# A change to a kernel

A Trainium2 kernel in raw Bass. Each change is traced through the code before it is run; then its result is given, and at the end why.

## The inputs

From the reference program:

~~~python
kernel_name = 'mk_adj_preln_d1_adj_r2_5dbf74'
_drawn_inputs = setup_inputs
def setup_inputs(seed: int=0):
    np.random.seed(seed)
    _w = jnp.asarray
    def _rec_inputs():
        import jax
        import jax.numpy as jnp
        _gk = jax.random.key(seed)
        x = 7.22e-05 + 1 * jax.random.normal(jax.random.fold_in(_gk, 1), (32, 256, 256), jnp.float32)
        _a = jax.random.bernoulli(jax.random.fold_in(_gk, 2), 0.0625, (256, 256))
        _a = jnp.logical_or(_a, jnp.swapaxes(_a, -1, -2))
        _a = jnp.logical_or(_a, jnp.eye(256, dtype=bool))
        _af = _a.astype(jnp.float32)
        _af = _af * jax.random.uniform(jax.random.fold_in(_gk, 3), (256, 256), jnp.float32, 0.05, 0.00390622)
        adj = _af
        return (x, adj)
    x, adj = _rec_inputs()
    def _L0_gnn_setup():
        import jax, jax.numpy as jnp
        import numpy as np
        B, N, D, T = (64, 128, 256, 3)
        def _lin(v, W, b):
            return jnp.einsum('...i,oi->...o', v, W) + b
        key = jax.random.key(seed)
        ks = jax.random.split(key, 12)
        s2 = 1.0 / np.sqrt(2 * D)
        s1 = 1.0 / np.sqrt(D)
        return {'x': jax.random.normal(ks[0], (B, N, D), jnp.float32), 'in_mat': jax.random.uniform(ks[1], (N, N), jnp.float32) / N, 'out_mat': jax.random.uniform(ks[2], (N, N), jnp.float32) / N, 'w3_w': jax.random.normal(ks[3], (D, 2 * D), jnp.float32) * s2, 'w3_b': jnp.zeros((D,), jnp.float32), 'u3_w': jax.random.normal(ks[4], (D, D), jnp.float32) * s1, 'u3_b': jnp.zeros((D,), jnp.float32), 'w4_w': jax.random.normal(ks[5], (D, 2 * D), jnp.float32) * s2, 'w4_b': jnp.zeros((D,), jnp.float32), 'w5_w': jax.random.normal(ks[6], (D, 2 * D), jnp.float32) * s2, 'w5_b': jnp.zeros((D,), jnp.float32), 'u5_w': jax.random.normal(ks[7], (D, D), jnp.float32) * s1, 'u5_b': jnp.zeros((D,), jnp.float32)}
    _L0_gnn_all = _L0_gnn_setup()
    _L0_gnn_in = {k: v for k, v in _L0_gnn_all.items() if k in ('w3_w', 'w3_b', 'u3_w', 'u3_b', 'w4_w', 'w4_b', 'w5_w', 'w5_b', 'u5_w', 'u5_b')}
    del _L0_gnn_all
    return {'x': x, 'adj': adj, 'L0_gnn_w3_w': _L0_gnn_in['w3_w'], 'L0_gnn_w3_b': _L0_gnn_in['w3_b'], 'L0_gnn_u3_w': _L0_gnn_in['u3_w'], 'L0_gnn_u3_b': _L0_gnn_in['u3_b'], 'L0_gnn_w4_w': _L0_gnn_in['w4_w'], 'L0_gnn_w4_b': _L0_gnn_in['w4_b'], 'L0_gnn_w5_w': _L0_gnn_in['w5_w'], 'L0_gnn_w5_b': _L0_gnn_in['w5_b'], 'L0_gnn_u5_w': _L0_gnn_in['u5_w'], 'L0_gnn_u5_b': _L0_gnn_in['u5_b']}
def setup_inputs(seed=0):
    import zlib
    import numpy as np
    out = dict(_drawn_inputs(seed))
    spreads = {'L0_gnn_w3_b': (0.0, 0.417),
     'L0_gnn_u3_b': (0.0, 0.345),
     'L0_gnn_w4_b': (0.0, 0.8),
     'L0_gnn_w5_b': (0.0, 0.1),
     'L0_gnn_u5_b': (0.0, 0.1)}
    factors = {}
    for name, (base, spread) in spreads.items():
        noise = np.random.default_rng([zlib.crc32(name.encode()), seed]).standard_normal(out[name].shape)
        drawn = base * np.exp(spread * noise) if base else spread * noise
        out[name] = jnp.asarray(drawn.astype(out[name].dtype))
    for name, factor in factors.items():
        out[name] = (out[name] * factor).astype(out[name].dtype)
    return out
~~~

## The kernel

This version passes the check below. Parts that the changes do not touch are left out, as marked.

~~~python
from contextlib import ExitStack
import concourse.bass as bass
from concourse import mybir
F32 = mybir.dt.float32
F32R = mybir.dt.float32r
ALU = mybir.AluOpType
ACT = mybir.ActivationFunctionType
P = 128
EPS = 1e-5
STEPS = 3
STREAMS = 2
QD = 4
QP = 32
def gated_graph_network(nc, x, adj, w3_w, w3_b, u3_w, u3_b, w4_w, w4_b, w5_w, w5_b, u5_w, u5_b, out):
    B, N, D = x.shape
    KC = D // P
    NC = N // P
    GB = 2
    COLS = GB * N
    RC = GB * NC
    GROUPS = B // GB
    ROUNDS = GROUPS // STREAMS
    TPR = STEPS * STREAMS
    RUN = RC * KC * QP
    TURN = 16
    SPILL = 16 * QD
    assert KC == 2 and NC == 2 and COLS == 512 and GROUPS % STREAMS == 0 and STREAMS == 2 and RUN == 256
    x_groups = x.rearrange("(g b) (c p) d -> g p b c d", b=GB, p=P)
# ... lines 29 to 31 left out
    with ExitStack() as ctx:
        def sb(name, shape, dt=F32):
            return ctx.enter_context(nc.sbuf_tensor(name, shape, dt))
        def sem(name):
            return ctx.enter_context(nc.semaphore(name))
        def per_stream(name, shape, dt=F32):
            return [sb(f"{name}{s}", shape, dt) for s in range(STREAMS)]
        MATS = ("adj", "u3", "w4", "w3", "w5", "u5")
# ... lines 40 to 45 stand in the diff
        identity = sb("identity", [P, P])
        bias_cols = sb("bias_cols", [P, 5, KC])
        gate_bias = sb("gate_bias", [P, 4, KC])
        table_warm = sb("table_warm", [P, 1])
# ... lines 50 to 55 stand in the diff
        mean_var = per_stream("mean_var", [P, RC, 2])
        var_eps = per_stream("var_eps", [P, RC])
        inv_std = per_stream("inv_std", [P, RC])
        mean_scaled = per_stream("mean_scaled", [P, RC])
        shift = per_stream("shift", [P, RC])
        h0_rows = per_stream("h0_rows", [P, RC, D])
# ... lines 62 to 65 left out
        nat_hi = per_stream("nat_hi", [P, RC, D], F32R)
        nat_lo = per_stream("nat_lo", [P, RC, D], F32R)
        h_t = per_stream("h_t", [P, KC, COLS])
        state_hi = per_stream("state_hi", [P, KC, COLS], F32R)
        state_lo = per_stream("state_lo", [P, KC, COLS], F32R)
        shared = sb("shared", [P, KC, COLS])
        z_gate = sb("z_gate", [P, KC, COLS])
        not_z = sb("not_z", [P, KC, COLS])
        kept_h = sb("kept_h", [P, KC, COLS])
        agg_hi = sb("agg_hi", [P, KC, COLS], F32R)
        agg_lo = sb("agg_lo", [P, KC, COLS], F32R)
        r_gate = sb("r_gate", [P, KC, COLS])
        rh_hi = sb("rh_hi", [P, KC, COLS], F32R)
        rh_lo = sb("rh_lo", [P, KC, COLS], F32R)
        cand = sb("cand", [P, KC, COLS])
        def bank_pair(name):
            return [ctx.enter_context(nc.psum_tensor(f"{name}{c}", [P, 512], F32)) for c in range(2)]
        agg_ps = bank_pair("agg_ps")
        z_ps = bank_pair("z_ps")
        r_ps = bank_pair("r_ps")
        cand_ps = bank_pair("cand_ps")
# ... lines 87 to 92 stand in the diff
        blank_set = sem("blank_set")
        identity_set = sem("identity_set")
        folded_sum = sem("folded_sum")
        mat_turned = sem("mat_turned")
# ... lines 97 to 102 stand in the diff
        ln_scale_done = sem("ln_scale_done")
        h0_done = sem("h0_done")
        h0_turned = sem("h0_turned")
        h0_t_saved = sem("h0_t_saved")
        h0_blocks_done = sem("h0_blocks_done")
        h0_landed = sem("h0_landed")
        out_done = sem("out_done")
        shared_mm = sem("shared_mm")
        agg_mm = sem("agg_mm")
        z_mm = sem("z_mm")
        r_mm = sem("r_mm")
        cand_mm = sem("cand_mm")
        turned_mm = sem("turned_mm")
        shared_saved = sem("shared_saved")
        agg_hi_done = sem("agg_hi_done")
        agg_lo_done = sem("agg_lo_done")
        z_done = sem("z_done")
        r_pre_done = sem("r_pre_done")
        r_done = sem("r_done")
        rh_done = sem("rh_done")
        rh_hi_done = sem("rh_hi_done")
        rh_lo_done = sem("rh_lo_done")
        cand_done = sem("cand_done")
        kept_done = sem("kept_done")
        z_cand_done = sem("z_cand_done")
# ... lines 128 to 132 left out
        state_hi_done = sem("state_hi_done")
        state_lo_done = sem("state_lo_done")
        nat_hi_done = sem("nat_hi_done")
        nat_lo_done = sem("nat_lo_done")
        def count(q, c):
            return 2 * q + (c + 1)
# ... lines 139 to 145 stand in the diff
                    slot(TPR * i + j, j, i, False, True)
            for j in range(STREAMS, TPR):
                slot(TPR * (ROUNDS - 1) + j, j, ROUNDS - 1, False, False)
        LAST = TPR * ROUNDS - 1
# ... lines 150 to 156 stand in the diff
            return h0_t[s][:].rearrange("p m (r k i) -> p k r m i", r=RC, k=KC)[:, c]
        def landed_rows(b):
            return h_rows[:].rearrange("p a (r f) -> p r a f", r=RC)[:, NC * b:NC * (b + 1)]
        def in_order(ap):
            return ap.rearrange("p r (a f) -> p r a f", a=QD)
        block = ctx.enter_context(nc.Block())
        @block.sync
        def _(sp):
            def load_x(g, s):
                sp.dma_start(x_in[s][:].rearrange("p (b c) d -> p b c d", b=GB),
                             x_groups[g]).then_inc(x_loaded[s], 16)
            def load_mat(m):
# ... lines 169 to 182 stand in the diff
                    sp.dma_start(h_scratch[:, :, a].rearrange("m i e -> i m e"),
                                 h_blocks[QP * a:QP * (a + 1)]).then_inc(h_spilled, 16)
                sp.wait_ge(h_spilled, SPILL * (p + 1))
                sp.dma_start(h_rows[:].rearrange("p a e -> p (a e)"),
                             h_scratch.rearrange("m i a e -> (m i) (a e)")).then_inc(h_landed, 16)
            def turn_first(u, s):
                sp.wait_ge(h0_blocks_done, KC * u)
                for m in range(QD):
                    sp.dma_start(h0_scratch[:, :, m].rearrange("a i e -> i a e"),
                                 h0_blocks[QP * m:QP * (m + 1)]).then_inc(h0_spilled, 16)
                sp.wait_ge(h0_spilled, SPILL * u)
                sp.dma_start(h0_t[s][:].rearrange("p m e -> p (m e)"),
# ... lines 195 to 200 stand in the diff
                sp.dma_start(x_out[s][:].rearrange("p (b c) d -> p b c d", b=GB),
                             x_groups[u]).then_inc(residual_loaded[s], 16)
            def store(u, s):
                sp.wait_ge(out_done, 2 * u + 2)
                sp.dma_start(out_groups[u], x_out[s][:].rearrange("p (b c) d -> p b c d", b=GB)
                             ).then_inc(stored[s], 16)
            def slot(q, j, i, first, more):
                back, back_t = place(j - 1)
                last_step = back_t == STEPS - 1
                if j == 2 and more:
                    for s in range(STREAMS):
# ... lines 212 to 225 stand in the diff
                sp.dma_start(out_groups[GROUPS - 1][:, b], x_out[1][:, NC * b:NC * (b + 1)]
                             ).then_inc(stored[1], 16)
            sp.wait_ge(stored[0], 16 * ROUNDS + 16)
            sp.wait_ge(stored[1], 16 * ROUNDS + 32)
        @block.gpsimd
        def _(pool):
            nc.gpsimd.memset(identity[:], 0.0).then_inc(consts_set, 1)
            nc.gpsimd.memset(eps_tile[:], EPS).then_inc(consts_set, 1)
            nc.gpsimd.memset(minus_half[:], -0.5).then_inc(consts_set, 1)
            nc.gpsimd.memset(minus_one[:], -1.0).then_inc(consts_set, 1)
# ... lines 236 to 265 stand in the diff
                ins.then_inc(h0_done, 1)
            def first_rows_hi(u, s):
                act.wait_ge(h0_done, u + 1)
                for b in range(GB):
                    part = slice(NC * b, NC * (b + 1))
                    nc.scalar.activation(nat_hi[s][:, part], h0_rows[s][:, part], ACT.Copy).then_inc(nat_hi_done, 1)
            def first_state_hi(s):
                for c in range(KC):
                    nc.scalar.activation(by_quadrant(state_hi[s][:, c]), first_state(s, c),
                                         ACT.Copy).then_inc(state_hi_done, 1)
            def update_cand(p):
                for c in range(KC):
# ... lines 278 to 318 stand in the diff
                    act.wait_ge(h_landed, TURN * q)
# ... lines 320 to 348 stand in the diff
        def _(dve):
            nc.vector.memset(table_warm[:], 0.0).then_inc(blank_set, 1)
            def layernorm_stats(s, loads):
                dve.wait_ge(x_loaded[s], 16 * loads)
                for rc in range(RC):
                    ins = nc.vector.bn_stats(stats[s][:, rc], x_in[s][:, rc])
                ins.then_inc(stats_done, 1)
            def layernorm_mean_var(s):
                for rc in range(RC):
                    ins = nc.vector.bn_aggr(mean_var[s][:, rc], stats[s][:, rc])
                ins.then_inc(mean_var_done, 1)
            def first_blocks(u, s):
                dve.wait_ge(h0_done, u + 1)
                for k in range(KC):
                    nc.vector.transpose(h0_blocks[:].rearrange("p a (r k i) -> p k r a i", r=RC, k=KC)[:, k],
                                        h0_rows[s][:].rearrange("p r (a j k) -> p k r a j", a=QD, k=KC)[:, k]
                                        ).then_inc(h0_blocks_done, 1)
            def first_rows_lo(q, s):
                for b in range(GB):
                    dve.wait_ge(nat_hi_done, count(q, b))
                    part = slice(NC * b, NC * (b + 1))
                    nc.vector.tensor_tensor(nat_lo[s][:, part], h0_rows[s][:, part],
                                            nat_hi[s][:, part].bitcast(F32), ALU.subtract).then_inc(nat_lo_done, 1)
            def first_state_lo(q, s):
                for c in range(KC):
                    dve.wait_ge(state_hi_done, count(q, c))
                    nc.vector.tensor_tensor(by_quadrant(state_lo[s][:, c]), first_state(s, c),
                                            by_quadrant(state_hi[s][:, c].bitcast(F32)),
                                            ALU.subtract).then_inc(state_lo_done, 1)
            def update(p, s):
                for c in range(KC):
                    dve.wait_ge(cand_done, count(p, c))
                    nc.vector.tensor_tensor(cand[:, c], z_gate[:, c], cand[:, c], ALU.mult).then_inc(z_cand_done, 1)
                    dve.wait_ge(kept_done, count(p, c))
                    dve.wait_ge(z_cand_done, count(p, c))
                    nc.vector.tensor_tensor(h_t[s][:, c], kept_h[:, c], cand[:, c], ALU.add).then_inc(h_done, 1)
            def blocks_of_h(p, s):
                for c in range(KC):
# ... lines 387 to 429 stand in the diff
                    first_rows_lo(q + 1, back)
                if not last_step:
                    for b in range(GB):
                        dve.wait_ge(nat_hi_done, count(q + 1, b))
# ... lines 434 to 443 stand in the diff
                    for b in range(GB):
                        mine = in_order(x_out[back][:, NC * b:NC * (b + 1)])
# ... lines 446 to 486 stand in the diff
            for b in range(GB):
                dve.wait_ge(turned_mm, b + 1)
                mine = x_out[1][:, NC * b:NC * (b + 1)].rearrange("p c (f k) -> p c k f", k=KC)
                nc.vector.tensor_tensor(mine, agg_ps[b][:].rearrange("p (c k f) -> p c k f", c=NC, k=KC), mine,
                                        ALU.add).then_inc(out_done, 1)
        @block.tensor
        def _(pe):
# ... lines 494 to 507 left out
            def waits(signal, q, o):
                return lambda k: pe.wait_ge(signal, count(q, k)) if o == 0 else None
            def wait_whole(signal, q, o):
                return lambda k: pe.wait_ge(signal, whole(q)) if o == 0 and k == 0 else None
            def aggregate(q, s):
                for d in range(KC):
                    cols_d = slice(P * d, P * (d + 1))
                    for b in range(GB):
# ... lines 516 to 522 left out
                        for c in range(NC):
                            rc = NC * b + c
                            mm = pe.matmul(dst, nat_lo[s][:, rc, cols_d], hi["adj"][:, c], start=False,
                                           stop=c == NC - 1)
                    mm.then_inc(agg_mm, 1)
            def close_cand(p):
# ... lines 529 to 567 stand in the diff
                    pe.wait_ge(folded_sum, folded.index(m) + 1)
                else:
                    pe.wait_ge(mat_loaded[m], 16)
                for k in range(2):
                    for o in range(2):
                        if m in on_state:
                            part = rows[m][:, o, 0:D].rearrange("p (f c) -> p c f", c=KC)[:, k]
                        else:
                            part = rows[m][:, o, P * k:P * (k + 1)]
# ... lines 577 to 595 stand in the diff
                pe.wait_ge(h_done, count(LAST, k))
                for b in range(GB):
                    for c in range(NC):
                        at = D * c + P * k
                        mm = pe.transpose(agg_ps[b][:, at:at + P],
                                          h_t[STREAMS - 1][:, k, N * b + P * c:N * b + P * (c + 1)], identity[:])
                    if k == KC - 1:
                        mm.then_inc(turned_mm, 1)
# ... lines 604 to 620 left out
~~~

## The check

Each version is built for the chip and then run in the instruction-level simulator with its race detector on. The run must end, and the outputs must be finite and agree with the reference within bounds. A version can fail by a data race, a semaphore race, a deadlock, NaN or inf, wrong values, a read of memory that it has not written, or a refusal by the build. The simulator fills memory that was never written with NaN and refuses most reads of bytes that still belong to an earlier tile.

## Change 1, to the kernel above

~~~diff
--- before.py
+++ after.py
@@ -40,6 +40,7 @@
         sources = {"adj": adj, "u3": u3_w, "w3": w3_w, "w4": w4_w, "w5": w5_w, "u5": u5_w}
         folded = ("w4", "w3", "w5")
         on_state = ("u3", "u5")
+        WARM_TURNS = 12
         rows = {m: sb(f"rows_{m}", [P, 2, sources[m].shape[1]]) for m in MATS}
         hi = {m: sb(f"{m}_hi", [P, 2, 256], F32R) for m in MATS}
         lo = {m: sb(f"{m}_lo", [P, 2, 256], F32R) for m in MATS}
@@ -50,6 +51,7 @@
         eps_tile = sb("eps_tile", [P, RC])
         minus_half = sb("minus_half", [P, RC])
         minus_one = sb("minus_one", [P, RC])
+        centred = sb("centred", [P, RC, D])
         x_in = per_stream("x_in", [P, RC, D])
         x_out = per_stream("x_out", [P, RC, D])
         stats = per_stream("stats", [P, RC, 6])
@@ -87,6 +89,7 @@
         mat_loaded = {m: sem(f"{m}_loaded") for m in MATS}
         bias_loaded = sem("bias_loaded")
         x_loaded = [sem(f"x_loaded{s}") for s in range(STREAMS)]
+        first_x_loaded = [sem(f"first_x_loaded{b}") for b in range(GB)]
         residual_loaded = [sem(f"residual_loaded{s}") for s in range(STREAMS)]
         stored = [sem(f"stored{s}") for s in range(STREAMS)]
         consts_set = sem("consts_set")
@@ -97,6 +100,13 @@
         mat_hi_set = sem("mat_hi_set")
         mat_lo_set = sem("mat_lo_set")
         bias_set = sem("bias_set")
+        first_stats_done = sem("first_stats_done")
+        first_mean_var_done = sem("first_mean_var_done")
+        first_var_eps_done = sem("first_var_eps_done")
+        first_inv_std_done = sem("first_inv_std_done")
+        first_scale_done = sem("first_scale_done")
+        first_nat_hi_done = sem("first_nat_hi_done")
+        centred_done = sem("centred_done")
         stats_done = sem("stats_done")
         mean_var_done = sem("mean_var_done")
         ln_chain = sem("ln_chain")
@@ -139,7 +149,6 @@
         def whole(q):
             return q + 1
         def run_slots(slot, engine):
-            slot(0, 0, -1, True, True)
             slot(1, 1, 0, False, True)
             with nc.Fori(0, ROUNDS - 1, engines=(engine.engine,), hint_back_edge=True) as i:
                 for j in range(STREAMS, TPR + STREAMS):
@@ -150,7 +159,7 @@
         def place(j):
             return j % STREAMS, (j // STREAMS) % STEPS
         def prep_bank(n):
-            return (*z_ps, *r_ps, *cand_ps)[n]
+            return (*z_ps, *r_ps, *agg_ps)[n]
         def by_quadrant(ap):
             return ap.rearrange("p (r m i) -> p r m i", r=RC, m=QD)
         def first_state(s, c):
@@ -169,14 +178,13 @@
                 sp.dma_start(rows[m][:], sources[m].rearrange("(p c) k -> p c k", c=2)).then_inc(mat_loaded[m], 16)
             for s in range(STREAMS):
                 sp.sem_inc(stored[s], 16)
-            load_x(0, 0)
-            load_mat("u3")
+            for b in range(GB):
+                sp.dma_start(x_in[0][:, NC * b:NC * (b + 1)], x_groups[0][:, b]).then_inc(first_x_loaded[b], 16)
+            load_mat("w4")
+            load_x(1, 1)
             load_mat("w3")
             for n, b in enumerate((w3_b, u3_b, w4_b, w5_b, u5_b)):
                 sp.dma_start(bias_cols[:, n], b.rearrange("(p c) -> p c", c=KC)).then_inc(bias_loaded, 16)
-            load_x(1, 1)
-            load_mat("w5")
-            load_mat("u5")
             def turn_rows(p):
                 sp.wait_ge(h_blocks_done, count(p, KC - 1))
                 for a in range(QD):
@@ -195,6 +203,7 @@
                              h0_scratch.rearrange("a i m e -> (a i) (m e)")).then_inc(h0_landed, 16)
             def refill(u, s):
                 sp.wait_ge(h0_done, u - 1)
+                sp.wait_ge(nat_hi_done, GB)
                 load_x(u, s)
             def load_residual(u, s, i):
                 sp.wait_ge(stored[s], 16 * i + 16)
@@ -212,14 +221,12 @@
                         refill(STREAMS * i + (STREAMS + s), s)
                 if j in (3, 4):
                     load_residual(STREAMS * i + (j - 3), j - 3, i)
-                if not first:
-                    turn_rows(q - 1)
+                turn_rows(q - 1)
                 if j in (4, 5) and more:
                     turn_first(STREAMS * i + (STREAMS + j - 4), j - 4)
-                if first:
-                    turn_first(1, 1)
-                if last_step and not first:
+                if last_step:
                     store(STREAMS * i + back, back)
+            turn_first(1, 1)
             run_slots(slot, sp)
             for b in range(GB):
                 sp.wait_ge(out_done, 2 * (GROUPS - 1) + b + 1)
@@ -236,30 +243,52 @@
             pool.wait_ge(consts_set, 4)
             nc.gpsimd.affine_select(out=identity[:], in_=identity[:], compare_op=ALU.not_equal, fill=1.0,
                                     base=0, pattern=[[-1, P]], channel_multiplier=1).then_inc(identity_set, 1)
-            def ln_scale(u, s):
-                pool.wait_ge(mean_var_done, u + 1)
+            def fold(m):
+                pool.wait_ge(mat_loaded[m], 16)
+                nc.gpsimd.tensor_tensor(rows[m][:, :, 0:D], rows[m][:, :, 0:D], rows[m][:, :, D:2 * D],
+                                        ALU.add).then_inc(folded_sum, 1)
+            def sum_biases():
+                pool.wait_ge(bias_loaded, 80)
+                for gate, (a, b) in enumerate(((0, 1), (2, 1), (3, 4))):
+                    nc.gpsimd.tensor_tensor(gate_bias[:, gate], bias_cols[:, a], bias_cols[:, b],
+                                            ALU.add).then_inc(bias_set, 1)
+                pool.wait_ge(bias_set, 3)
+                nc.gpsimd.tensor_tensor(gate_bias[:, 3], gate_bias[:, 0], minus_one[:, 0:KC],
+                                        ALU.mult).then_inc(bias_set, 1)
+            def ln_scale(n, s):
+                pool.wait_ge(mean_var_done, n + 1)
                 nc.gpsimd.tensor_tensor(var_eps[s][:], mean_var[s][:, :, 1], eps_tile[:], ALU.add).then_inc(ln_chain, 1)
-                pool.wait_ge(ln_chain, 3 * u + 1)
+                pool.wait_ge(ln_chain, 3 * n + 1)
                 nc.gpsimd.tensor_tensor(inv_std[s][:], var_eps[s][:], minus_half[:], ALU.pow).then_inc(ln_chain, 1)
-                pool.wait_ge(ln_chain, 3 * u + 2)
+                pool.wait_ge(ln_chain, 3 * n + 2)
                 nc.gpsimd.tensor_tensor(mean_scaled[s][:], mean_var[s][:, :, 0], inv_std[s][:],
                                         ALU.mult).then_inc(ln_chain, 1)
-                pool.wait_ge(ln_chain, 3 * u + 3)
+                pool.wait_ge(ln_chain, 3 * n + 3)
                 nc.gpsimd.tensor_tensor(shift[s][:], mean_scaled[s][:], minus_one[:],
                                         ALU.mult).then_inc(ln_scale_done, 1)
-            for s in range(STREAMS):
-                ln_scale(s, s)
-            with pool.Fori(1, ROUNDS) as i:
+            def first_inv_std(n, s, part):
+                pool.wait_ge(first_var_eps_done, n)
+                span = slice(part[0], part[-1] + 1)
+                nc.gpsimd.tensor_tensor(inv_std[s][:, span], var_eps[s][:, span], minus_half[:, span],
+                                        ALU.pow).then_inc(first_inv_std_done, 1)
+            for b in range(GB):
+                first_inv_std(b + 1, 0, range(NC * b, NC * (b + 1)))
+            for m in folded:
+                fold(m)
+            first_inv_std(GB + 1, 1, range(RC))
+            sum_biases()
+            with pool.Fori(0, ROUNDS - 1) as i:
                 for s in range(STREAMS):
                     ln_scale(STREAMS * i + s, s)
         @block.scalar
         def _(act):
             act.dma_start(rows["adj"][:], adj.rearrange("(c p) k -> p c k", p=P)).then_inc(mat_loaded["adj"], 16)
-            act.dma_start(rows["w4"][:], w4_w.rearrange("(p c) k -> p c k", c=2)).then_inc(mat_loaded["w4"], 16)
+            act.dma_start(rows["u3"][:], u3_w.rearrange("(p c) k -> p c k", c=2)).then_inc(mat_loaded["u3"], 16)
             act.wait_ge(blank_set, 1)
             nc.scalar.activation(table_warm[:], table_warm[:], ACT.Sigmoid)
-            def normalise(u, s):
-                act.wait_ge(ln_scale_done, u + 1)
+            act.dma_start(rows["w5"][:], w5_w.rearrange("(p c) k -> p c k", c=2)).then_inc(mat_loaded["w5"], 16)
+            act.dma_start(rows["u5"][:], u5_w.rearrange("(p c) k -> p c k", c=2)).then_inc(mat_loaded["u5"], 16)
+            def normalise(s):
                 for rc in range(RC):
                     ins = nc.scalar.activation(h0_rows[s][:, rc], x_in[s][:, rc], ACT.Relu,
                                                bias=shift[s][:, rc:rc + 1], scale=inv_std[s][:, rc:rc + 1])
@@ -278,41 +307,43 @@
                     act.wait_ge(cand_mm, count(p, c))
                     nc.scalar.activation(cand[:, c], cand_ps[c][:], ACT.Tanh,
                                          bias=gate_bias[:, 2, c:c + 1]).then_inc(cand_done, 1)
+            def save_agg_hi(q):
+                for c in range(KC):
+                    act.wait_ge(agg_mm, count(q, c))
+                    nc.scalar.activation(agg_hi[:, c], agg_ps[c][:], ACT.Copy).then_inc(agg_hi_done, 1)
+            def save_shared(q):
+                for c in range(KC):
+                    act.wait_ge(shared_mm, count(q, c))
+                    nc.scalar.activation(shared[:, c], z_ps[c][:], ACT.Copy).then_inc(shared_saved, 1)
+            def reset(q):
+                for c in range(KC):
+                    act.wait_ge(r_pre_done, count(q, c))
+                    nc.scalar.activation(r_gate[:, c], r_gate[:, c], ACT.Sigmoid,
+                                         bias=gate_bias[:, 1, c:c + 1]).then_inc(r_done, 1)
+                for c in range(KC):
+                    act.wait_ge(rh_done, count(q, c))
+                    nc.scalar.activation(rh_hi[:, c], r_gate[:, c], ACT.Copy).then_inc(rh_hi_done, 1)
+            def z_sigmoids(q, c):
+                act.wait_ge(z_mm, count(q, c))
+                nc.scalar.activation(z_gate[:, c], z_ps[c][:], ACT.Sigmoid, bias=gate_bias[:, 0, c:c + 1])
+                nc.scalar.activation(not_z[:, c], z_ps[c][:], ACT.Sigmoid, scale=-1.0,
+                                     bias=gate_bias[:, 3, c:c + 1]).then_inc(z_done, 1)
             def slot(q, j, i, first, more):
                 s, t = place(j)
                 back, back_t = place(j - 1)
                 last_step = back_t == STEPS - 1
                 u_next = STREAMS * i + (STREAMS + back)
-                if not first:
-                    update_cand(q - 1)
-                for c in range(KC):
-                    act.wait_ge(agg_mm, count(q, c))
-                    nc.scalar.activation(agg_hi[:, c], agg_ps[c][:], ACT.Copy).then_inc(agg_hi_done, 1)
-                if first:
-                    normalise(1, 1)
+                update_cand(q - 1)
+                save_agg_hi(q)
                 if not last_step:
                     for c in range(KC):
                         act.wait_ge(h_done, count(q - 1, c))
                         nc.scalar.activation(state_hi[back][:, c], h_t[back][:, c], ACT.Copy).then_inc(state_hi_done, 1)
-                for c in range(KC):
-                    act.wait_ge(shared_mm, count(q, c))
-                    nc.scalar.activation(shared[:, c], z_ps[c][:], ACT.Copy).then_inc(shared_saved, 1)
-                for c in range(KC):
-                    act.wait_ge(r_pre_done, count(q, c))
-                    nc.scalar.activation(r_gate[:, c], r_gate[:, c], ACT.Sigmoid,
-                                         bias=gate_bias[:, 1, c:c + 1]).then_inc(r_done, 1)
-                for c in range(KC):
-                    act.wait_ge(rh_done, count(q, c))
-                    nc.scalar.activation(rh_hi[:, c], r_gate[:, c], ACT.Copy).then_inc(rh_hi_done, 1)
-                def z_sigmoids(c):
-                    act.wait_ge(z_mm, count(q, c))
-                    nc.scalar.activation(z_gate[:, c], z_ps[c][:], ACT.Sigmoid, bias=gate_bias[:, 0, c:c + 1])
-                    nc.scalar.activation(not_z[:, c], z_ps[c][:], ACT.Sigmoid, scale=-1.0,
-                                         bias=gate_bias[:, 3, c:c + 1]).then_inc(z_done, 1)
-                if not first:
-                    act.wait_ge(kept_done, count(q - 1, KC - 1))
-                    act.wait_ge(z_cand_done, count(q - 1, KC - 1))
-                z_sigmoids(0)
+                save_shared(q)
+                reset(q)
+                act.wait_ge(kept_done, count(q - 1, KC - 1))
+                act.wait_ge(z_cand_done, count(q - 1, KC - 1))
+                z_sigmoids(q, 0)
                 if last_step and more:
                     first_rows_hi(u_next, back)
                 if not last_step:
@@ -320,29 +351,49 @@
                     for b in range(GB):
                         nc.scalar.activation(in_order(nat_hi[back][:, NC * b:NC * (b + 1)]), landed_rows(b),
                                              ACT.Copy).then_inc(nat_hi_done, 1)
-                z_sigmoids(1)
+                z_sigmoids(q, 1)
                 if last_step and more:
                     act.wait_ge(h0_landed, TURN * u_next)
                     first_state_hi(back)
                 if more and j in (STEPS, STEPS + 1):
-                    normalise(STREAMS * i + (STREAMS + j - STEPS), j - STEPS)
+                    act.wait_ge(ln_scale_done, STREAMS * i + (1 + j - STEPS))
+                    normalise(j - STEPS)
             def mat_hi(n):
                 act.wait_ge(mat_turned, n + 1)
                 nc.scalar.activation(hi[MATS[n]][:].rearrange("p k o -> p (k o)"), prep_bank(n)[:],
                                      ACT.Copy).then_inc(mat_hi_set, 1)
+            def first_nat_hi(b):
+                act.wait_ge(first_scale_done, b + 1)
+                for c in range(NC):
+                    rc = NC * b + c
+                    nc.scalar.activation(nat_hi[0][:, rc], x_in[0][:, rc], ACT.Relu, bias=shift[0][:, rc:rc + 1],
+                                         scale=inv_std[0][:, rc:rc + 1]
+                                         ).then_inc(nat_hi_done if c == NC - 1 else first_nat_hi_done, 1)
             mat_hi(0)
+            first_nat_hi(0)
             mat_hi(1)
-            normalise(0, 0)
-            first_rows_hi(0, 0)
+            first_nat_hi(1)
             mat_hi(2)
             for c in range(KC):
                 act.wait_ge(h0_turned, c + 1)
-                nc.scalar.activation(first_state(0, c), by_quadrant(agg_ps[c][:]), ACT.Copy).then_inc(h0_t_saved, 1)
-            act.wait_ge(h0_t_saved, 2)
-            first_state_hi(0)
-            for n in range(3, len(MATS)):
-                mat_hi(n)
+                nc.scalar.activation(state_hi[0][:, c], cand_ps[c][:], ACT.Relu).then_inc(state_hi_done, 1)
+            save_agg_hi(0)
+            mat_hi(3)
+            save_shared(0)
+            mat_hi(4)
+            for c in range(KC):
+                act.wait_ge(state_lo_done, c + 1)
+                nc.scalar.activation(first_state(0, c), by_quadrant(cand_ps[c][:]), ACT.Relu).then_inc(h0_t_saved, 1)
+            mat_hi(5)
+            act.wait_ge(first_scale_done, GB + 1)
+            normalise(1)
             act.wait_ge(bias_set, 4)
+            reset(0)
+            z_sigmoids(0, 0)
+            first_rows_hi(1, 1)
+            z_sigmoids(0, 1)
+            act.wait_ge(h0_landed, TURN)
+            first_state_hi(1)
             run_slots(slot, act)
             update_cand(LAST)
         @block.vector
@@ -387,43 +438,53 @@
                     dve.wait_ge(h_done, count(p, c))
                     nc.vector.transpose(h_blocks[:].rearrange("p m (r j k) -> p k r m j", r=RC, k=KC)[:, c],
                                         by_quadrant(h_t[s][:, c])).then_inc(h_blocks_done, 1)
+            def save_agg_lo(q):
+                for c in range(KC):
+                    dve.wait_ge(agg_hi_done, count(q, c))
+                    nc.vector.tensor_tensor(agg_lo[:, c], agg_ps[c][:], agg_hi[:, c].bitcast(F32),
+                                            ALU.subtract).then_inc(agg_lo_done, 1)
+            def r_sums(q):
+                for c in range(KC):
+                    dve.wait_ge(r_mm, count(q, c))
+                    dve.wait_ge(shared_saved, count(q, c))
+                    nc.vector.tensor_tensor(r_gate[:, c], r_ps[c][:], shared[:, c], ALU.add).then_inc(r_pre_done, 1)
+            def reset_state(q, old):
+                for c in range(KC):
+                    dve.wait_ge(r_done, count(q, c))
+                    nc.vector.tensor_tensor(by_quadrant(r_gate[:, c]), by_quadrant(r_gate[:, c]), old(c),
+                                            ALU.mult).then_inc(rh_done, 1)
+            def save_rh_lo(q):
+                dve.wait_ge(rh_hi_done, count(q, KC - 1))
+                nc.vector.tensor_tensor(rh_lo[:], r_gate[:], rh_hi[:].bitcast(F32), ALU.subtract).then_inc(rh_lo_done, 1)
+            def keep_state(q, old):
+                for c in range(KC):
+                    dve.wait_ge(z_done, count(q, c))
+                    nc.vector.tensor_tensor(by_quadrant(kept_h[:, c]), by_quadrant(not_z[:, c]), old(c),
+                                            ALU.mult).then_inc(kept_done, 1)
             def slot(q, j, i, first, more):
                 s, t = place(j)
                 back, back_t = place(j - 1)
                 last_step = back_t == STEPS - 1
-                if not first:
-                    update(q - 1, back)
-                    blocks_of_h(q - 1, back)
-                for c in range(KC):
-                    dve.wait_ge(agg_hi_done, count(q, c))
-                    nc.vector.tensor_tensor(agg_lo[:, c], agg_ps[c][:], agg_hi[:, c].bitcast(F32),
-                                            ALU.subtract).then_inc(agg_lo_done, 1)
+                update(q - 1, back)
+                blocks_of_h(q - 1, back)
+                save_agg_lo(q)
                 if not last_step:
                     for c in range(KC):
                         dve.wait_ge(state_hi_done, count(q + 1, c))
                         nc.vector.tensor_tensor(state_lo[back][:, c], h_t[back][:, c],
                                                 state_hi[back][:, c].bitcast(F32),
                                                 ALU.subtract).then_inc(state_lo_done, 1)
-                if first:
-                    first_blocks(1, 1)
                 if j in (4, 5) and more:
                     dve.wait_ge(h0_landed, TURN * (STREAMS * i + (STREAMS + j - 5)))
                     first_blocks(STREAMS * i + (STREAMS + j - 4), j - 4)
                 def old(c):
                     return first_state(s, c) if t == 0 else by_quadrant(h_t[s][:, c])
-                for c in range(KC):
-                    dve.wait_ge(r_mm, count(q, c))
-                    dve.wait_ge(shared_saved, count(q, c))
-                    nc.vector.tensor_tensor(r_gate[:, c], r_ps[c][:], shared[:, c], ALU.add).then_inc(r_pre_done, 1)
-                for c in range(KC):
-                    dve.wait_ge(r_done, count(q, c))
-                    nc.vector.tensor_tensor(by_quadrant(r_gate[:, c]), by_quadrant(r_gate[:, c]), old(c),
-                                            ALU.mult).then_inc(rh_done, 1)
+                r_sums(q)
+                reset_state(q, old)
                 if j in (2, 3) and more:
-                    layernorm_stats(j - 2, i + 2)
-                    dve.wait_ge(stats_done, STREAMS * i + j + 1)
-                dve.wait_ge(rh_hi_done, count(q, KC - 1))
-                nc.vector.tensor_tensor(rh_lo[:], r_gate[:], rh_hi[:].bitcast(F32), ALU.subtract).then_inc(rh_lo_done, 1)
+                    layernorm_stats(j - 2, i + (2 if j == 3 else 1))
+                    dve.wait_ge(stats_done, STREAMS * i + (j - 1))
+                save_rh_lo(q)
                 if j in (2, 3) and more:
                     layernorm_mean_var(j - 2)
                 if last_step and more:
@@ -434,10 +495,7 @@
                         nc.vector.tensor_tensor(in_order(nat_lo[back][:, NC * b:NC * (b + 1)]), landed_rows(b),
                                                 in_order(nat_hi[back][:, NC * b:NC * (b + 1)].bitcast(F32)),
                                                 ALU.subtract).then_inc(nat_lo_done, 1)
-                for c in range(KC):
-                    dve.wait_ge(z_done, count(q, c))
-                    nc.vector.tensor_tensor(by_quadrant(kept_h[:, c]), by_quadrant(not_z[:, c]), old(c),
-                                            ALU.mult).then_inc(kept_done, 1)
+                keep_state(q, old)
                 if last_step and not first:
                     dve.wait_ge(residual_loaded[back], 16 * i + 16)
                     dve.wait_ge(h_landed, TURN * q)
@@ -446,41 +504,77 @@
                         nc.vector.tensor_tensor(mine, landed_rows(b), mine, ALU.add).then_inc(out_done, 1)
                 if last_step and more:
                     first_state_lo(q + 1, back)
-            def fold(m):
-                dve.wait_ge(mat_loaded[m], 16)
-                nc.vector.tensor_tensor(rows[m][:, :, 0:D], rows[m][:, :, 0:D], rows[m][:, :, D:2 * D],
-                                        ALU.add).then_inc(folded_sum, 1)
             def mat_lo(n):
                 m = MATS[n]
                 dve.wait_ge(mat_hi_set, n + 1)
                 nc.vector.tensor_tensor(lo[m][:].rearrange("p k o -> p (k o)"), prep_bank(n)[:],
                                         hi[m][:].rearrange("p k o -> p (k o)").bitcast(F32),
                                         ALU.subtract).then_inc(mat_lo_set, 1)
-            def sum_biases():
-                dve.wait_ge(bias_loaded, 80)
-                for gate, (a, b) in enumerate(((0, 1), (2, 1), (3, 4))):
-                    nc.vector.tensor_tensor(gate_bias[:, gate], bias_cols[:, a], bias_cols[:, b],
-                                            ALU.add).then_inc(bias_set, 1)
-                dve.wait_ge(bias_set, 3)
-                nc.vector.tensor_scalar(gate_bias[:, 3], gate_bias[:, 0], -1.0, None, ALU.mult).then_inc(bias_set, 1)
-            layernorm_stats(0, 1)
-            dve.wait_ge(stats_done, 1)
-            layernorm_mean_var(0)
-            fold("w4")
+            def first_mean_var(n, s, part):
+                for rc in part:
+                    ins = nc.vector.bn_stats(stats[s][:, rc], x_in[s][:, rc])
+                ins.then_inc(first_stats_done, 1)
+                dve.wait_ge(first_stats_done, n)
+                for rc in part:
+                    ins = nc.vector.bn_aggr(mean_var[s][:, rc], stats[s][:, rc])
+                ins.then_inc(first_mean_var_done, 1)
+                dve.wait_ge(first_mean_var_done, n)
+                span = slice(part[0], part[-1] + 1)
+                nc.vector.tensor_scalar(var_eps[s][:, span], mean_var[s][:, span, 1], EPS, None,
+                                        ALU.add).then_inc(first_var_eps_done, 1)
+            def first_shift(n, s, part):
+                dve.wait_ge(first_inv_std_done, n)
+                span = slice(part[0], part[-1] + 1)
+                nc.vector.scalar_tensor_tensor(shift[s][:, span], mean_var[s][:, span, 0], -1.0, inv_std[s][:, span],
+                                               ALU.mult, ALU.mult).then_inc(first_scale_done, 1)
+            def centre(b):
+                for c in range(NC):
+                    rc = NC * b + c
+                    ins = nc.vector.tensor_scalar(centred[:, rc], x_in[0][:, rc], inv_std[0][:, rc:rc + 1],
+                                                  shift[0][:, rc:rc + 1], ALU.mult, ALU.add)
+                ins.then_inc(centred_done, 1)
+            def first_nat_lo(b):
+                dve.wait_ge(centred_done, b + 1)
+                dve.wait_ge(nat_hi_done, b + 1)
+                part = slice(NC * b, NC * (b + 1))
+                nc.vector.scalar_tensor_tensor(nat_lo[0][:, part], centred[:, part], 0.0,
+                                               nat_hi[0][:, part].bitcast(F32), ALU.max,
+                                               ALU.subtract).then_inc(nat_lo_done, 1)
+            halves = [range(NC * b, NC * (b + 1)) for b in range(GB)]
+            for b in range(GB):
+                dve.wait_ge(first_x_loaded[b], 16)
+                first_mean_var(b + 1, 0, halves[b])
+            first_shift(1, 0, halves[0])
             mat_lo(0)
+            dve.wait_ge(first_scale_done, 1)
+            centre(0)
+            first_shift(2, 0, halves[1])
+            first_nat_lo(0)
+            dve.wait_ge(first_scale_done, 2)
+            centre(1)
             mat_lo(1)
-            fold("w3")
-            first_rows_lo(0, 0)
+            first_nat_lo(1)
             mat_lo(2)
-            fold("w5")
-            first_state_lo(0, 0)
+            for c in range(KC):
+                dve.wait_ge(state_hi_done, c + 1)
+                nc.vector.scalar_tensor_tensor(state_lo[0][:, c], cand_ps[c][:], 0.0, state_hi[0][:, c].bitcast(F32),
+                                               ALU.max, ALU.subtract).then_inc(state_lo_done, 1)
+            save_agg_lo(0)
             mat_lo(3)
-            sum_biases()
+            dve.wait_ge(x_loaded[1], 16)
+            first_mean_var(3, 1, range(RC))
             mat_lo(4)
+            first_shift(3, 1, range(RC))
+            r_sums(0)
             mat_lo(5)
-            layernorm_stats(1, 1)
-            dve.wait_ge(stats_done, 2)
-            layernorm_mean_var(1)
+            first_blocks(1, 1)
+            for c in range(KC):
+                dve.wait_ge(h0_t_saved, c + 1)
+            reset_state(0, lambda c: first_state(0, c))
+            save_rh_lo(0)
+            first_rows_lo(1, 1)
+            keep_state(0, lambda c: first_state(0, c))
+            first_state_lo(1, 1)
             run_slots(slot, dve)
             update(LAST, STREAMS - 1)
             dve.wait_ge(residual_loaded[1], 16 * ROUNDS)
@@ -529,39 +623,35 @@
                 for o in range(KC):
                     product(cand_ps[o], "u5", o, rh_hi, rh_lo, waits(rh_hi_done, p, o), wait_whole(rh_lo_done, p, o),
                             False, cand_mm)
+            def state_product(q, s):
+                for o in range(KC):
+                    product(z_ps[o], "u3", o, state_hi[s], state_lo[s], waits(state_hi_done, q, o),
+                            waits(state_lo_done, q, o), True, shared_mm)
+            def reset_product(q, o):
+                product(r_ps[o], "w4", o, agg_hi, agg_lo, waits(agg_hi_done, q, o), waits(agg_lo_done, q, o),
+                        True, r_mm)
+            def update_product(q, o):
+                pe.wait_ge(shared_saved, count(q, o))
+                product(z_ps[o], "w3", o, agg_hi, agg_lo, waits(agg_hi_done, q, o), waits(agg_lo_done, q, o),
+                        False, z_mm)
+            def open_cand(q, o):
+                product(cand_ps[o], "w5", o, agg_hi, agg_lo, waits(agg_hi_done, q, o),
+                        waits(agg_lo_done, q, o), True, None)
             def slot(q, j, i, first, more):
                 s, t = place(j)
-                if first:
-                    pe.wait_ge(mat_lo_set, 1)
-                    pe.wait_ge(h0_t_saved, 2)
-                else:
-                    close_cand(q - 1)
+                close_cand(q - 1)
                 aggregate(q, s)
-                if first:
-                    pe.wait_ge(mat_lo_set, 2)
                 for o in range(KC):
-                    if not first:
-                        pe.wait_ge(z_done, count(q - 1, o))
-                    product(z_ps[o], "u3", o, state_hi[s], state_lo[s], waits(state_hi_done, q, o),
-                            waits(state_lo_done, q, o), True, shared_mm)
-                if first:
-                    pe.wait_ge(mat_lo_set, 4)
+                    pe.wait_ge(z_done, count(q - 1, o))
+                state_product(q, s)
                 for o in range(KC):
-                    if not first:
-                        pe.wait_ge(r_pre_done, count(q - 1, o))
-                    product(r_ps[o], "w4", o, agg_hi, agg_lo, waits(agg_hi_done, q, o), waits(agg_lo_done, q, o),
-                            True, r_mm)
+                    pe.wait_ge(r_pre_done, count(q - 1, o))
+                    reset_product(q, o)
                 for o in range(KC):
-                    pe.wait_ge(shared_saved, count(q, o))
-                    product(z_ps[o], "w3", o, agg_hi, agg_lo, waits(agg_hi_done, q, o), waits(agg_lo_done, q, o),
-                            False, z_mm)
-                if first:
-                    pe.wait_ge(mat_lo_set, 6)
+                    update_product(q, o)
                 for o in range(KC):
-                    if not first:
-                        pe.wait_ge(cand_done, count(q - 1, o))
-                    product(cand_ps[o], "w5", o, agg_hi, agg_lo, waits(agg_hi_done, q, o),
-                            waits(agg_lo_done, q, o), True, None)
+                    pe.wait_ge(cand_done, count(q - 1, o))
+                    open_cand(q, o)
             def turn_mat(n):
                 m = MATS[n]
                 if m in folded:
@@ -577,19 +667,68 @@
                         at = 256 * k + P * o
                         mm = pe.transpose(prep_bank(n)[:, at:at + P], part, identity[:])
                 mm.then_inc(mat_turned, 1)
+            def first_aggregate_hi(b):
+                cols_b = slice(N * b, N * (b + 1))
+                for c in range(NC):
+                    rc = NC * b + c
+                    if c == 0:
+                        pe.wait_ge(first_nat_hi_done, b + 1)
+                    else:
+                        pe.wait_ge(nat_hi_done, b + 1)
+                    for d in range(KC):
+                        pe.matmul(agg_ps[d][:, cols_b], nat_hi[0][:, rc, P * d:P * (d + 1)], hi["adj"][:, c],
+                                  start=rc == 0, stop=False, skip_group_check=True)
+                    if rc == 0:
+                        pe.wait_ge(mat_lo_set, 1)
+                    for d in range(KC):
+                        pe.matmul(agg_ps[d][:, cols_b], nat_hi[0][:, rc, P * d:P * (d + 1)], lo["adj"][:, c],
+                                  start=False, stop=False, skip_group_check=True)
+            def first_aggregate_lo(b):
+                pe.wait_ge(nat_lo_done, b + 1)
+                for d in range(KC):
+                    for c in range(NC):
+                        mm = pe.matmul(agg_ps[d][:, N * b:N * (b + 1)], nat_lo[0][:, NC * b + c, P * d:P * (d + 1)],
+                                       hi["adj"][:, c], start=False, stop=c == NC - 1, skip_group_check=True)
+                    if b == GB - 1:
+                        mm.then_inc(agg_mm, 1)
+            def turn_first_rows(b):
+                pe.wait_ge(centred_done, b + 1)
+                for k in range(KC):
+                    for rc in range(NC * b, NC * (b + 1)):
+                        part = centred[:, rc].rearrange("p (f c) -> p c f", c=KC)[:, k]
+                        mm = pe.transpose(cand_ps[k][:, P * rc:P * (rc + 1)], part, identity[:])
+                    if b == GB - 1:
+                        mm.then_inc(h0_turned, 1)
             pe.wait_ge(identity_set, 1)
+            for n in range(WARM_TURNS):
+                pe.transpose(agg_ps[1][:, 0:P], identity[:], identity[:])
             turn_mat(0)
             turn_mat(1)
+            pe.wait_ge(mat_hi_set, 1)
+            first_aggregate_hi(0)
             turn_mat(2)
-            pe.wait_ge(h0_done, 1)
-            for k in range(KC):
-                for rc in range(RC):
-                    part = h0_rows[0][:, rc].rearrange("p (f c) -> p c f", c=KC)[:, k]
-                    mm = pe.transpose(agg_ps[k][:, P * rc:P * (rc + 1)], part, identity[:])
-                mm.then_inc(h0_turned, 1)
+            turn_first_rows(0)
+            first_aggregate_hi(1)
+            first_aggregate_lo(0)
+            turn_first_rows(1)
+            first_aggregate_lo(1)
             turn_mat(3)
+            pe.wait_ge(mat_lo_set, 2)
+            state_product(0, 0)
+            pe.wait_ge(agg_lo_done, 1)
             turn_mat(4)
+            pe.wait_ge(mat_lo_set, 3)
+            reset_product(0, 0)
+            pe.wait_ge(mat_lo_set, 4)
+            reset_product(0, 1)
             turn_mat(5)
+            for o in range(KC):
+                update_product(0, o)
+            pe.wait_ge(mat_lo_set, 5)
+            pe.wait_ge(h0_t_saved, KC)
+            for o in range(KC):
+                open_cand(0, o)
+            pe.wait_ge(mat_lo_set, 6)
             run_slots(slot, pe)
             close_cand(LAST)
             for k in range(KC):
~~~

### Trace

1. The diff in order.
   - New names: `WARM_TURNS`, `centred` [P, RC, D] (4 KiB per partition), `first_x_loaded[b]` and seven semaphores for the first round.
   - `run_slots`: slot 0 is dropped, its work now written out before the loop.
   - `prep_bank`: entries 4 and 5 move from `cand_ps` to `agg_ps`.
   - Sync: x group 0 arrives as two halves, weight loads move, `refill` gains `nat_hi_done >= GB`, `turn_first(1, 1)` precedes the slots.
   - Pool: takes `fold`, `sum_biases` and the first `pow` steps; the `ln_scale` loop starts at n = 0.
   - Scalar: `normalise(s)` loses its own wait; `first_nat_hi`, helpers and a written-out slot 0 appear.
   - Vector: first statistics, `centre`, `first_nat_lo`, helpers, slot 0 written out.
   - Tensor: `first_aggregate_hi/lo`, `turn_first_rows`, slot 0 written out.

2. x halves. `first_mean_var(1, 0, ...)` follows `first_x_loaded[0] >= 16`, and the second half has its own semaphore. `x_loaded[0]` now lacks the first load, so the loop waits for `i + 1` loads at j = 2 and `i + 2` at j = 3. At i = 0 these are 16 and 32. The counts agree.

3. First statistics. Each half runs bn_stats, waits on `first_stats_done` n, runs bn_aggr, waits on `first_mean_var_done` n, then writes `var_eps`. Pool waits on `first_var_eps_done` n before `pow`, and Vector waits on `first_inv_std_done` n before `shift`. Then `centre(0)` follows `first_scale_done >= 1`, and `centre(1)` follows 2. Every same-engine read after write carries a semaphore.

4. Loop LayerNorm counts. Shared semaphores now start at group 2. `stats_done` waits are 1 and 2 at i = 0; `ln_scale(0, 0)` waits for `mean_var_done >= 1` and `ln_chain` 1, 2, 3; `ln_scale(1, 1)` waits for 4, 5, 6. Scalar waits for `ln_scale_done` 1 at j = 3 and 2 at j = 4. These were renumbered consistently.

5. PSUM accumulation. Does the first aggregate lose bits? `start=rc == 0` holds only for b = 0, c = 0, once per bank `agg_ps[d]`. Columns 256 to 511 then have clear bits, and b = 1 overwrites first and adds after. The Trainium skill's PSUM page describes this idiom: the flag clears a whole bank, later groups on disjoint columns find clear bits. `WARM_TURNS` transposes into `agg_ps[1]` come earlier on the same in-order engine. The sums stand.

6. Bank reuse. `turn_mat(4)` writes `agg_ps[0]` after `agg_lo_done >= 1`, the last read of that bank. `turn_mat(5)` writes `agg_ps[1]`; `reset_product(0, 0)` has already waited for `agg_lo_done` 2 through `waits(agg_lo_done, 0, 0)` at k = 1. `z_ps` is overwritten after `mat_lo_set >= 2`, `r_ps[0]` after 3, `r_ps[1]` after 4. `cand_ps` is read by Scalar, then Vector, then Scalar, chained by `state_hi_done` and `state_lo_done`; `open_cand` waits for `h0_t_saved >= 2`. No collision.

7. Progress of slot 0, written out. Scalar: `mat_hi` 0 to 2, `state_hi`, `save_agg_hi(0)`, `mat_hi(3)`, `save_shared(0)`, `mat_hi(4)`, the h0 copies, `mat_hi(5)`, `normalise(1)`. Vector: `state_lo`, `save_agg_lo(0)`, `mat_lo(3)`, stream 1 statistics, `mat_lo(4)`, `first_shift(3)`, `r_sums(0)`, `mat_lo(5)`. Tensor's `turn_mat(5)` needs only `mat_lo_set >= 4` before it, which Vector gives earlier. `first_shift(3)` needs the Pool `pow` for stream 1, which follows the folds only. All four engines get past these points, and `normalise(1)` runs.

8. What does `h0_done` count now? Its sole increment is `ins.then_inc(h0_done, 1)`, after the rc loop in `normalise`, one per call. The old prelude called `normalise(0, 0)`, then slot 0 called `normalise(1, 1)`, so group u finished at u + 1. The new prelude calls only `normalise(1)`. Group 0 takes `first_nat_hi`, which increments `first_nat_hi_done` and `nat_hi_done`, never `h0_done`. After the prelude's one call `h0_done` is 1.

9. Who waits on it? `first_blocks(u, s)` keeps `dve.wait_ge(h0_done, u + 1)`. Vector calls `first_blocks(1, 1)` right after `mat_lo(5)`, so it waits for 2. `first_rows_hi(1, 1)` on Scalar likewise waits for 2 through `act.wait_ge(h0_done, u + 1)`. Both are unchanged context lines.

10. Can a second increment arrive? The next `normalise` call is in `slot` at j = 3, inside `run_slots(slot, act)`. Scalar must first pass `reset(0)`. Its first half needs `r_pre_done`, given by `r_sums(0)`; its second half waits for `rh_done >= 1`. That comes from `reset_state(0, ...)` on Vector, placed after `first_blocks(1, 1)`. Vector waits for `h0_done >= 2`, while Scalar waits for `rh_done`. Even past it, Scalar's own `first_rows_hi(1, 1)` would wait for 2. The omitted ranges 29 to 31, 62 to 65, 128 to 132, 494 to 507, 516 to 522 and 604 to 620 are not printed; the printed code has no `sem_inc` on `h0_done`, the only initial credit being for `stored`.

11. Does the rest stop too? Sync's `turn_first(1, 1)` waits for `h0_blocks_done >= 2`, which needs the blocked transposes. Tensor enters slot 1 and waits in `close_cand(0)` on `rh_hi_done`. Pool's `ln_scale(0, 0)` waits for `mean_var_done >= 1`, set only by Vector's loop. No engine can move.

12. The same shift touches `refill(3, 1)`, which waits for `h0_done >= 2` at j = 2 though the second increment comes at j = 3. That lies behind the first stop.

13. Weighing. The other new accesses close, the riskiest being the reuse of `agg_ps` for matrix turns, closed by the `agg_lo_done` waits. The missing `h0_done` increment does not depend on timing: the run should stop in the prelude, with Vector waiting for 2 against a value of 1, before any output is stored.

Verdict before the run: it deadlocks (chance of passing: 3 in 100).

### Result

The version deadlocked.

~~~text
DeadlockException: Deadlock detected!
simulate(): machine quiescent with 55 timeline(s) still parked — deadlock:
  core 0 I-1783: parked on SemWait { wait: SyncWait { sync_type: semaphore, id: 153, ant_name: Some("rh_hi_done"), wait_mode: sem_ge_imm, wait_value: Some(1), wait_reg: None }, receive_overhead_ns: 29 }
  core 0 I-1803: parked on Devic
~~~

## Trying a fix

Steps 8 to 10 found it; step 12 named the same slip in `refill`. The message's `rh_hi_done` with `wait_value` 1 is Tensor's `close_cand(0)`, stranded behind it; the second entry is cut. Group u now finishes at `h0_done` u, so all three waits must drop by one.

~~~diff
--- before.py
+++ after.py
@@ -203,5 +203,5 @@
                              h0_scratch.rearrange("a i m e -> (a i) (m e)")).then_inc(h0_landed, 16)
             def refill(u, s):
-                sp.wait_ge(h0_done, u - 1)
+                sp.wait_ge(h0_done, u - 2)
                 sp.wait_ge(nat_hi_done, GB)
                 load_x(u, s)
@@ -295,5 +295,5 @@
                 ins.then_inc(h0_done, 1)
             def first_rows_hi(u, s):
-                act.wait_ge(h0_done, u + 1)
+                act.wait_ge(h0_done, u)
                 for b in range(GB):
                     part = slice(NC * b, NC * (b + 1))
@@ -410,5 +410,5 @@
                 ins.then_inc(mean_var_done, 1)
             def first_blocks(u, s):
-                dve.wait_ge(h0_done, u + 1)
+                dve.wait_ge(h0_done, u)
                 for k in range(KC):
                     nc.vector.transpose(h0_blocks[:].rearrange("p a (r k i) -> p k r a i", r=RC, k=KC)[:, k],
~~~

`first_blocks(1, 1)` and `first_rows_hi(1, 1)` now wait for 1, which `normalise(1)` supplies. `refill(3, 1)` also waits for 1. `refill(2, 0)` waits for 0, but `nat_hi_done` covers Scalar's reads of `x_in[0]`, and the preceding `turn_first(1, 1)` follows Vector's `centre` calls. Later groups keep their order. The remaining risk is a second fault in the first round that the early stop hid; the traced counts show none. Chance of passing: 88 in 100.

The patched version passed the check.

The run confirms that the prelude and the loop now pass the check; the patched version was not run on a chip. The patch cures the fault and gives up no printed overlap. No run tested its three hunks one by one, so the need for the `refill` line rests on step 12. "Group u now finishes at `h0_done` u" holds from group 1 on. Another place to mend would be Scalar's prelude, with one increment for group 0 (not run).

## Why change 1 failed

The deciding rule, that a wait blocks until its count is reached, is in the code. Before the change, `normalise(0, 0)` gave the increment that the offset in `u + 1` counts, so these waits could be met. The Trainium skill's page on debugging hangs names unsatisfiable semaphore waits as a cause of hangs, so a chip would hang too (not run).

The trace in hindsight. The forecast was right. Steps 8 to 10 decided it, and step 11's Tensor wait fits the printed one. Step 7 is false twice. "needs only `mat_lo_set >= 4`" omits the other waits before `turn_mat(5)`, such as `mat_loaded["u5"]` at 16 and `folded_sum` at 3. "follows the folds only" omits `first_var_eps_done` at 3; Vector supplies that in `first_mean_var(3, 1, range(RC))`, so progress still holds. Step 6's claim about `agg_lo_done` 2 rests on the left-out body of `product`. Step 12's second stop, `refill(3, 1)`, is gone from the patched version, where it waits for the 1 that the prelude supplies. That pass does not settle step 10's doubt about an unseen increment, since the lower waits would be met with one too; the deadlock of the failing version speaks against it.

To carry over. When a first round is written out by hand and one of its calls replaced, list every semaphore that the old call raised, and recount each kept wait on it, such as `u + 1` or `u - 1` here, against the increments left.
